# A change to a kernel

A Trainium2 kernel in Tile. Each change is traced through the code before it is run; then its result is given, and at the end why.

## The inputs

The reference program's inputs, by name, type and shape:

~~~text
x: float32 [8, 512, 512]
ctx_1024: float32 [8, 77, 512]
L0_xattn_Wq: float32 [512, 512]
L0_xattn_bq: float32 [512]
L0_xattn_Wk: float32 [512, 512]
L0_xattn_bk: float32 [512]
L0_xattn_Wv: float32 [512, 512]
L0_xattn_bv: float32 [512]
L0_xattn_Wo: float32 [512, 512]
L0_xattn_bo: float32 [512]
L0_ffn_ln1_weight: float32 [512]
L0_ffn_ln1_bias: float32 [512]
L0_ffn_ln2_weight: float32 [512]
L0_ffn_ln2_bias: float32 [512]
L0_ffn_qkv_weight: float32 [768, 512]
L0_ffn_proj_weight: float32 [512, 512]
L0_ffn_router_weight: float32 [512, 8]
L0_ffn_moe_w1: float32 [8, 512, 1024]
L0_ffn_moe_w2: float32 [8, 1024, 512]
~~~

## The kernel

This version passes the check below. Parts that the changes do not touch are left out, as marked.

~~~python
from contextlib import ExitStack
import concourse.bass as bass
import concourse.tile as tile
from concourse import mybir
from concourse._compat import with_exitstack
from concourse.masks import make_identity
F32 = mybir.dt.float32
FR = mybir.dt.float32r
I32 = mybir.dt.int32
AF = mybir.ActivationFunctionType
ALU = mybir.AluOpType
AX = mybir.AxisListType
PSUM = bass.MemoryType.PSUM
DRAM = bass.MemoryType.DRAM
P = 128
D = 512
C = D // P
S = 8
L = 512
NB = L // P
NT = S * NB
SK = 77
HPC = 4
HK = HPC * SK
KCH = 103
KOFF = (0, 103, 205)
G = 4
QKV = 768
QH = QKV // 2
LAGS = dict(ao=2, z=-1, cross=-5, z2=6, q=-1, sc=0, so=2, route=6, log=6, pl=7, s0=8, s1=8, at=1, n1=-5, n2=2, nz=-2, nz2=5, load=-6, soon=2, from_=25, per=2, tight=0, t0=30)
E = 8
F = 1024
FC = F // P
CAP = 1280
J = CAP // P
EPS = 1e-5
SCALE = 32.0 ** -0.5
NEG = -1.0e30
ZW = D + E
@with_exitstack
# ... lines 41 to 45 left out
):
    nc = tc.nc
    v, act, gp, pe = nc.vector, nc.scalar, nc.gpsimd, nc.tensor
    const = ctx.enter_context(tc.tile_pool(name="const", bufs=1))
    dram = ctx.enter_context(tc.tile_pool(name="dram", bufs=1, space=DRAM))
    zbuf = dram.tile([S * L, ZW], F32, name="zbuf")
    xbbuf = dram.tile([S * L, D], F32, name="xbbuf")
    obuf = dram.tile([S, P, C, 2, L], F32, name="obuf")
    vbuf = dram.tile([S, SK, 2, D], F32, name="vbuf")
    ident = const.tile([P, P], F32, name="ident")
    make_identity(nc, ident)
    ones_f = const.tile([P, P], F32, name="ones_f")
    gp.memset(ones_f, 1.0)
    ones = const.tile([P, P], FR, name="ones")
    v.tensor_copy(ones, ones_f)
    before_f = const.tile([P, P], F32, name="before_f")
# ... lines 62 to 65 left out
    before = const.tile([P, P], FR, name="before")
    v.tensor_copy(before, before_f)
    mhalf = const.tile([P, 2, NB], F32, name="mhalf")
    gp.memset(mhalf, -0.5)
    vecs = []
    def vec(ap, name):
        t = const.tile([P, C], F32, name=name)
        vecs.append((t, ap))
        return t
    bq_s, bk_s = vec(bq, "bq_s"), vec(bk, "bk_s")
    l1w, l1b = vec(ln1w, "l1w"), vec(ln1b, "l1b")
    l2w, l2b = vec(ln2w, "l2w"), vec(ln2b, "l2b")
    gidx = const.tile([P, E * J], I32, name="gidx")
    sidx = const.tile([P, E * J], I32, name="sidx")
    cnt = const.tile([P, E], I32, name="cnt")
    def passes(out, hi_l, lo_l, hi_r, lo_r, first, last, pin=False):
        ins = pe.matmul(out, hi_l, hi_r, start=first, stop=False)
        if pin:
            tc.keep_in_program_order(ins)
        pe.matmul(out, hi_l, lo_r, start=False, stop=False)
        pe.matmul(out, lo_l, hi_r, start=False, stop=last)
    def split(hi, lo, src, hi_eng, lo_eng):
        (hi_eng.copy if hi_eng is act else hi_eng.tensor_copy)(hi, src)
        lo_eng.tensor_tensor(lo, src, hi, ALU.subtract)
    def minus_mean_r(pool, mv, r):
        t = pool.tile(list(r.shape), F32, name="nmr")
        gp.tensor_tensor(t, mv[:, :, 0:1].rearrange("p t o -> p (t o)"), r, ALU.mult)
        gp.tensor_scalar(t, t, -1.0, None, ALU.mult)
        return t
    def load_weight(raws, hi, lo, w, n, tag="raw"):
        for c in range(C):
            raw = raws.tile([P, QKV], F32, name="raw", tag=tag)
            nc.sync.dma_start(out=raw[:, 0:n], in_=w[c * P : (c + 1) * P, :])
            split(hi[:, c, :], lo[:, c, :], raw[:, 0:n], act, v)
    with ExitStack() as st1:
        px = st1.enter_context(tc.tile_pool(name="a_x", bufs=2))
        pxt = st1.enter_context(tc.tile_pool(name="a_xt", bufs=2))
        pwq = st1.enter_context(tc.tile_pool(name="a_wq", bufs=1))
        pkt = st1.enter_context(tc.tile_pool(name="a_kt", bufs=1))
        pd0 = st1.enter_context(tc.tile_pool(name="a_d0", bufs=1))
        wts = st1.enter_context(tc.tile_pool(name="a_w", bufs=1))
        ps_t = st1.enter_context(tc.tile_pool(name="a_ps_t", bufs=2, space=PSUM))
        wq_h = pwq.tile([P, C, D], FR, name="wq_h")
        wq_l = pwq.tile([P, C, D], FR, name="wq_l")
        identr = wts.tile([P, P], FR, name="identr")
        v.tensor_copy(identr, ident)
        cmask_f = wts.tile([P, HPC, SK], F32, name="cmask_f")
        gp.memset(cmask_f, 0.0)
# ... lines 114 to 117 left out
        cmask = wts.tile([P, HK], FR, name="cmask")
        v.tensor_copy(cmask, cmask_f.rearrange("p j k -> p (j k)"))
        bo_s = pkt.tile([P, D], F32, name="bo_s")
        kT = pkt.tile([P, C, S * SK], F32, name="kT")
        kdiag = [
            p.tile([P, 2, C, HPC, SK], FR, name=f"kdiag{i}") for i, p in enumerate((pd0, wts))
        ]
        vdiag = [
            p.tile([KCH, 2, 3, C, P], FR, name=f"vdiag{i}") for i, p in enumerate((pd0, wts))
        ]
        for t in kdiag:
            gp.memset(t.bitcast(F32), 0.0)
        for t in vdiag:
            gp.memset(t.bitcast(F32), 0.0)
        xs, xTs, qs, pTs, scs = {}, {}, {}, {}, {}
        def load_x(s):
            x4 = px.tile([P, NB, D], F32, name="x4")
            nc.sync.dma_start(
                out=x4, in_=x[s * L : (s + 1) * L, :].rearrange("(t p) d -> p t d", p=P)
            )
            xs[s] = [x4]
        def stats_x(s, t):
            if t == 0:
                xs[s].append(px.tile([P, NB, 2], F32, name="mv"))
            st = px.tile([P, 6], F32, name="st")
            v.bn_stats(st, xs[s][0][:, t, :])
            v.bn_aggr(xs[s][1][:, t, :], st)
        def norm_x(s):
            mv = xs[s].pop()
            r = px.tile([P, NB], F32, name="r")
            gp.tensor_scalar(r, mv[:, :, 1:2].rearrange("p t o -> p (t o)"), EPS, None, ALU.add)
            gp.tensor_tensor(r, r, mhalf[:, 0, :], ALU.pow)
            xs[s] += [r, minus_mean_r(px, mv, r)]
            xTs[s] = pxt.tile([P, 2, C, L], FR, name="xT")
        def transpose_x(s, t):
            x4, r, nmr = xs[s]
            xn = px.tile([P, D], F32, name="xn")
            gp.tensor_scalar(
                xn, x4[:, t, :], r[:, t : t + 1], nmr[:, t : t + 1], ALU.mult, ALU.add
            )
            tps = ps_t.tile([P, C, P], F32, name="tp")
            for c in range(C):
                pe.transpose(tps[:, c, :], xn[:, c * P : (c + 1) * P], ident)
            ts = slice(t * P, (t + 1) * P)
            split(xTs[s][:, 0, :, ts], xTs[s][:, 1, :, ts], tps, act, v)
            gp.tensor_tensor(x4[:, t, :], x4[:, t, :], bo_s, ALU.add)
            if t == NB - 1:
                nc.sync.dma_start(
                    out=xbbuf[s * L : (s + 1) * L, :].rearrange("(t p) d -> p t d", p=P), in_=x4
                )
        with ExitStack() as st0:
            kp = st0.enter_context(tc.tile_pool(name="k_w", bufs=1))
            kr = st0.enter_context(tc.tile_pool(name="k_r", bufs=4))
            kv2 = st0.enter_context(tc.tile_pool(name="k_v", bufs=2))
            ps_k = st0.enter_context(tc.tile_pool(name="k_ps", bufs=2, space=PSUM))
            ps_v = st0.enter_context(tc.tile_pool(name="k_psv", bufs=2, space=PSUM))
            wk_h = kp.tile([P, C, D], FR, name="wk_h")
            wk_l = kp.tile([P, C, D], FR, name="wk_l")
            ct_h = kp.tile([P, C, S * SK], FR, name="ct_h")
            ct_l = kp.tile([P, C, S * SK], FR, name="ct_l")
            wv_h = kp.tile([P, C, D], FR, name="wv_h")
            wv_l = kp.tile([P, C, D], FR, name="wv_l")
            def take(hi, lo, src, n, c):
                raw = kr.tile([P, S * SK], F32, name="raw")
                nc.sync.dma_start(out=raw[:, 0:n], in_=src[c * P : (c + 1) * P, :])
                split(hi[:, c, :], lo[:, c, :], raw[:, 0:n], act, v)
            for c in range(C):
                take(ct_h, ct_l, ctxT, S * SK, c)
# ... lines 186 to 190 left out
            bv_s = kp.tile([P, D], F32, name="bv_s")
            nc.sync.dma_start(out=bv_s, in_=bv.partition_broadcast(P))
            nc.sync.dma_start(out=bo_s, in_=bo.partition_broadcast(P))
            load_x(0)
            for c in range(C):
                take(wq_h, wq_l, Wq, D, c)
            load_x(1)
            for m2 in range(C // 2):
                ms = (2 * m2, 2 * m2 + 1)
                kps = {m: ps_k.tile([P, 2, 512], F32, name="kps") for m in ms}
                for c in range(C):
                    for m in ms:
                        ws = slice(m * P, (m + 1) * P)
                        for h in range(2):
                            cols = slice(h * HK, (h + 1) * HK)
                            passes(
                                kps[m][:, h, 0:HK], wk_h[:, c, ws], wk_l[:, c, ws],
                                ct_h[:, c, cols], ct_l[:, c, cols], c == 0, c == C - 1,
                            )
# ... lines 210 to 214 left out
            for s in range(S):
                vps = ps_v.tile([SK, D], F32, name="vps")
                ks = slice(s * SK, (s + 1) * SK)
                for c in range(C):
                    passes(
# ... lines 220 to 222 left out
                raw = kr.tile([P, S * SK], F32, name="raw")
                vf = raw[:SK, 0:D]
                v.tensor_tensor(vf, vps, bv_s[:SK, :], ALU.add)
                vr = kv2.tile([SK, 2, D], FR, name="vr")
                split(vr[:, 0, :], vr[:, 1, :], vf, act, gp)
                nc.sync.dma_start(out=vbuf[s], in_=vr.bitcast(F32))
        p5, p4, p2, p3 = (
            st1.enter_context(tc.tile_pool(name=f"a_{n}", bufs=n, reuse_waits="tile"))
            for n in (5, 4, 2, 3)
        )
        ps_s = st1.enter_context(tc.tile_pool(name="a_ps_s", bufs=2, space=PSUM, reuse_waits="tile"))
        ps_m = st1.enter_context(tc.tile_pool(name="a_ps_m", bufs=2, space=PSUM, reuse_waits="tile"))
        def keys(s, j):
            kd = kdiag[s % 2]
            rows = slice(32 * j, 32 * j + 32)
            split(
                kd[rows, 0, :, j, :], kd[rows, 1, :, j, :],
                kT[rows, :, s * SK : (s + 1) * SK], act, gp,
            )
        def values(s):
            vd = vdiag[s % 2]
            for i in range(3):
                for j in range(HPC):
                    own = max(KOFF[i], i * KCH)
                    a, b = max(own, j * SK), min(KOFF[i] + KCH, (j + 1) * SK)
                    if a < b:
                        for hl in range(2):
                            nc.sync.dma_start(
                                out=vd[a - KOFF[i] : b - KOFF[i], hl, i, :, 32 * j : 32 * j + 32]
                                .bitcast(F32),
                                in_=vbuf[s, a - j * SK : b - j * SK, hl, :].rearrange(
                                    "k (c d) -> k c d", c=C
                                )[:, :, 32 * j : 32 * j + 32],
                            )
        def queries(s, m):
            qps = ps_m.tile([P, L], F32, name="mm")
            ws = slice(m * P, (m + 1) * P)
            for c in range(C):
                passes(
                    qps, wq_h[:, c, ws], wq_l[:, c, ws], xTs[s][:, 0, c, :], xTs[s][:, 1, c, :],
                    c == 0, c == C - 1,
                )
            q = p5.tile([P, 2, L], FR, name="q")
            act.activation(q[:, 0, :], qps, AF.Identity, bias=bq_s[:, m : m + 1])
            v.scalar_tensor_tensor(
                q[:, 1, :], qps, bq_s[:, m : m + 1], q[:, 0, :], ALU.add, ALU.subtract
            )
            qs[s, m] = q
        def scores(s, c, tp):
            q, kd = qs[s, c], kdiag[s % 2]
            kc = [kd[:, hl, c, :, :].rearrange("p j k -> p (j k)") for hl in range(2)]
            sps = ps_s.tile([P, 2, 512], F32, name="sps")
            for k in range(2):
                t = 2 * tp + k
                ts = slice(t * P, (t + 1) * P)
                if t == 0:
                    pe.matmul(sps[:, k, 0:HK], identr, cmask, start=True, stop=False)
                passes(sps[:, k, 0:HK], q[:, 0, ts], q[:, 1, ts], kc[0], kc[1], t > 0, True)
            sv = sps[:, :, 0:HK].rearrange("p k (j n) -> p k j n", n=SK)
            mx = p3.tile([P, 2, HPC], F32, name="mx")
            v.tensor_reduce(mx, sv, AX.X, ALU.max)
            gp.tensor_scalar(mx, mx, -SCALE, None, ALU.mult)
            sc = p4.tile([P, 2, HPC, SK], F32, name="sc")
            sm = p4.tile([P, 2, HPC], F32, name="sm")
            for k in range(2):
                for j in range(HPC):
                    act.activation(
                        sc[:, k, j, :], sps[:, k, j * SK : (j + 1) * SK], AF.Exp,
                        bias=mx[:, k, j : j + 1], scale=SCALE,
                        accum_out=sm[:, k, j : j + 1] if tp else None,
                    )
            scs[s, c, tp] = sc, sm
        def normalise_p(s, c, tp):
            sc, sm = scs[s, c, tp]
            if tp == 0:
                v.tensor_reduce(sm, sc, AX.X, ALU.add)
            v.reciprocal(sm, sm)
            gp.tensor_tensor(
                sc, sc, sm.unsqueeze(3).to_broadcast([P, 2, HPC, SK]), ALU.mult
            )
        def transpose_p(s, c, tp):
            if tp == 0:
                pTs[s, c] = p2.tile([KCH, 2, 3, L], FR, name="pT")
            pT, sc = pTs[s, c], scs.pop((s, c, tp))[0]
            for k in range(2):
                t = 2 * tp + k
                scf = sc[:, k, :, :].rearrange("p j n -> p (j n)")
                tps = ps_t.tile([P, C, P], F32, name="tp")
                for i in range(3):
                    pe.transpose(tps[:KCH, i, :], scf[:, KOFF[i] : KOFF[i] + KCH], ident)
                ts = slice(t * P, (t + 1) * P)
                split(pT[:, 0, :, ts], pT[:, 1, :, ts], tps[:KCH, 0:3, :], act, v)
        def attend(s, c):
            pT, vd = pTs.pop((s, c)), vdiag[s % 2]
            ops = ps_m.tile([P, L], F32, name="mm")
            for i in range(3):
                passes(
                    ops, vd[:, 0, i, c, :], vd[:, 1, i, c, :], pT[:, 0, i, :], pT[:, 1, i, :],
                    i == 0, i == 2,
                )
            o = p3.tile([P, 2, L], FR, name="o")
            split(o[:, 0, :], o[:, 1, :], ops, act, v)
            nc.sync.dma_start(out=obuf[s, :, c, :, :], in_=o.bitcast(F32))
        def unit(h):
            return h // 8, h // 2 % 4, h % 2
        H = S * C * 2
        for h in range(-14, H + 3):
            if 0 <= h < H:
                scores(*unit(h))
            if 0 <= h - 1 < H:
                normalise_p(*unit(h - 1))
            if 0 <= h - 2 < H:
                transpose_p(*unit(h - 2))
            if 0 <= h - 3 < H and h % 2 == 0:
                attend(*unit(h - 3)[:2])
            for s in range(S):
                d = h - 8 * s
                if d == -14 and s > 1:
                    load_x(s)
                if -12 <= d < -8:
                    stats_x(s, d + 12)
                if d == -9:
                    norm_x(s)
                if -8 <= d < -4:
                    transpose_x(s, d + 8)
                if -6 <= d < -2:
                    keys(s, d + 6)
                if d == -3:
                    values(s)
                if d in (-4, -2, 0, 2):
                    queries(s, d // 2 + 2)
    with ExitStack() as st2:
        def pool(name, bufs, **kw):
            return st2.enter_context(
                tc.tile_pool(name=name, bufs=bufs, reuse_waits="tile", **kw)
            )
# ... lines 359 to 371 left out
        phid = pool("b_hid", 9)
        ps_t = pool("b_ps_t", 2, space=PSUM)
        ps_m = pool("b_ps_m", 4, space=PSUM)
        ps_r = pool("b_ps_r", 1, space=PSUM)
        ps_i = pool("b_ps_i", 1, space=PSUM)
        wo_h = pwo.tile([P, C, D], FR, name="wo_h")
        wo_l = pwo.tile([P, C, D], FR, name="wo_l")
        load_weight(p4, wo_h, wo_l, Wo, D, "pr")
        def in_columns(b):
            t = pz.tile([P, D], F32, name="z").rearrange("p (c n) -> p c n", c=C)
            v.tensor_copy(t, b.unsqueeze(2).to_broadcast([P, C, P]))
            return t
        bc = in_columns(l1b)
        wqkv_h = pwqkv.tile([P, C, QKV], FR, name="wqkv_h")
        wqkv_l = pwqkv.tile([P, C, QKV], FR, name="wqkv_l")
        bps = [ps_m.tile([P, D], F32, name="mm") for _ in range(2)]
        for c in range(C):
            raw = p4.tile([P, QKV], F32, name="raw", tag="pr")
# ... lines 390 to 394 left out
            for h in range(2):
                pe.matmul(
                    bps[h][:, 0:QH], bc[:, c, :], raw[:, h * QH : (h + 1) * QH],
                    start=(c == 0), stop=(c == C - 1),
                )
        qb = pwqkv.tile([64, 2, QH], FR, name="qb")
        gp.memset(qb.bitcast(F32), 0.0)
        for h in range(2):
            hi = p4.tile([P, QH], FR, name="hi", tag="pr")
# ... lines 404 to 406 left out
        taken = wp.tile([P, E], FR, name="taken")
        gp.memset(taken.bitcast(F32), 0.0)
        idps = ps_i.tile([P, E * J], F32, name="idps")
        wpr_h = wp.tile([P, C, D], FR, name="wpr_h")
        wpr_l = wp.tile([P, C, D], FR, name="wpr_l")
        wrt = wp.tile([P, C, E], F32, name="wrt")
        rb = wp.tile([P, E], F32, name="rb")
        lsb = wp.tile([P, S, NB, E], F32, name="lsb")
        tok1 = wp.tile([P, S, NB], F32, name="tok1")
        first = wp.tile([P, NB, E], F32, name="first")
        ebase = wp.tile([P, NB, E], F32, name="ebase")
        col = wp.tile([P, P], F32, name="col")
        def prepare_later_steps():
            load_weight(p4, wpr_h, wpr_l, projT, D, "pr")
            nc.sync.dma_start(out=wrt, in_=router.rearrange("(c p) d -> p c d", p=P))
            bps = ps_r.tile([P, NB, E], F32, name="lps")
            bc = in_columns(l2b)
            for c in range(C):
                pe.matmul(
                    bps[:, 0, :], bc[:, c, :], wrt[:, c, :], start=(c == 0), stop=(c == C - 1)
                )
# ... lines 428 to 430 left out
            tok_i = wp.tile([P, S, NB], I32, name="tok_i")
            gp.iota(tok_i, pattern=[[L, S], [P, NB]], base=1, channel_multiplier=1)
            v.tensor_copy(tok1, tok_i)
            int8s = wp.tile([P, NB, E], I32, name="int8s")
# ... lines 435 to 437 left out
            col_i = wp.tile([P, P], I32, name="col_i")
            gp.iota(col_i, pattern=[[1, P]], base=0, channel_multiplier=0)
            v.tensor_copy(col, col_i)
        def transposed(src):
            tps = ps_t.tile([P, C, P], F32, name="tp")
            for c in range(C):
                ins = pe.transpose(tps[:, c, :], src[:, c * P : (c + 1) * P], ident)
                if c == 0:
                    tc.keep_in_program_order(ins)
            return tps
        HS = S // 2
        tiles = [(s, 0) for s in range(HS)]
# ... lines 450 to 453 left out
        kvs = {}
        ress, hids, zs, qs, scs, aos, z2s, mvs, rs = ({} for _ in range(9))
        def add_stats(key, k, ps, dst):
            if k % 2 == 0:
                mvs[key, k // 2] = psm.tile([P, 2, 2], F32, name=f"mv{key}")
            mv = mvs[key, k // 2][:, k % 2, :]
            v.scalar_tensor_tensor(dst, ps, 1.0, dst, ALU.mult, ALU.add, accum_out=mv[:, 0:1])
            v.tensor_scalar(mv[:, 0:1], mv[:, 0:1], -1.0 / D, None, ALU.mult)
            act.activation(ps, dst, AF.Square, bias=mv[:, 0:1], accum_out=mv[:, 1:2])
        def load(k):
            s, t = tiles[k]
            r0 = s * L + t * P
            res = pres.tile([P, D], F32, name="res")
            nc.sync.dma_start(out=res, in_=xbbuf[r0 : r0 + P, :])
            oT = pot.tile([P, C, 2, P], FR, name="oT")
            nc.sync.dma_start(out=oT.bitcast(F32), in_=obuf[s, :, :, :, t * P : (t + 1) * P])
            ress[k] = res, oT
        def cross_out(k):
            res, oT = ress[k]
            wps = ps_m.tile([P, D], F32, name="mm")
            for c in range(C):
                passes(
                    wps, oT[:, c, 0, :], oT[:, c, 1, :], wo_h[:, c, :], wo_l[:, c, :],
                    c == 0, c == C - 1, c == 0,
                )
            add_stats(1, k, wps, res)
        def norm1(u):
            mv = mvs.pop((1, u))
            var = mv[:, :, 1:2].rearrange("p t o -> p (t o)")
            r = psm.tile([P, 2, 2], F32, name="r")
            gp.tensor_scalar(r[:, 0, :], var, 1.0 / D, EPS, ALU.mult, ALU.add)
            gp.tensor_scalar(r[:, 1, :], var, (1.0 + EPS) / D, EPS * EPS, ALU.mult, ALU.add)
            gp.tensor_tensor(r, r, mhalf[:, :, 0:2], ALU.pow)
            nmr = psm.tile([P, 2, 2], F32, name="nmr1")
            mean = mv[:, :, 0:1].rearrange("p t o -> p o t")
            gp.tensor_tensor(nmr, r, mean.to_broadcast([P, 2, 2]), ALU.mult)
            rs[1, u] = r, nmr
        def norm_z(k):
            r, nmr = rs[1, k // 2]
            u = k % 2
            hid = phid.tile([P, D], F32, name="hid")
            z = pz.tile([P, D], F32, name="z")
            for i, dst in ((1, z), (0, hid)):
                act.activation(
                    dst, ress[k][0], AF.Identity, bias=nmr[:, i, u : u + 1],
                    scale=r[:, i, u : u + 1],
                )
            hids[k] = hid
            zs[k] = z
        def turn_z(k):
            hl = pz.tile([P, 2, C, P], FR, name="zThl")
            split(hl[:, 0], hl[:, 1], transposed(zs.pop(k)), act, v)
            zs[k] = hl
        def queries(k):
            s, t = tiles[k]
            hl = zs.pop(k)
            if s == 0:
                kvs[t] = pkv.tile([P, S, G, 64], F32, name="kv")
            q = pq.tile([P, G, 32, HPC], F32, name="q")
            for h in range(2):
                qps = ps_m.tile([P, D], F32, name="mm")
                cols = slice(h * QH, (h + 1) * QH)
                ins = pe.matmul(qps[:, 0:QH], ones[0:64, :], qb[:, h, :], start=True, stop=False)
                tc.keep_in_program_order(ins)
                for c in range(C):
                    passes(
                        qps[:, 0:QH], hl[:, 0, c, :], hl[:, 1, c, :],
                        wqkv_h[:, c, cols], wqkv_l[:, c, cols], False, c == C - 1,
                    )
                qv = qps[:, 0:QH].rearrange("p (g x) -> p g x", g=2)
                gs = slice(2 * h, 2 * h + 2)
                act.copy(
                    q[:, gs].rearrange("p g d j -> p g j d"),
                    qv[:, :, 0:128].rearrange("p g (j d) -> p g j d", d=32),
                )
                act.copy(kvs[t][:, s, gs, :], qv[:, :, 128:192])
            qs[k] = q
        def scores(k):
            s, t = tiles[k]
            n = s + 1
            q = qs.pop(k)
            sc = p3.tile([P, G, S, HPC], F32, name="sc")
            for g in range(G):
                pr = p4.tile([P, S, 32, HPC], F32, name="pr")
                gp.tensor_tensor(
                    pr[:, 0:n],
                    q[:, g].unsqueeze(1).to_broadcast([P, n, 32, HPC]),
                    kvs[t][:, 0:n, g, 0:32].unsqueeze(3).to_broadcast([P, n, 32, HPC]),
                    ALU.mult,
                )
                v.tensor_reduce(
                    sc[:, g, 0:n, :], pr[:, 0:n].rearrange("p n d j -> p n j d"), AX.X, ALU.add
                )
            scv = sc[:, :, 0:n, :]
            by_key = scv.rearrange("p g n j -> p g j n")
            mx = p2.tile([P, G, HPC], F32, name="mx")
            v.tensor_reduce(mx, by_key, AX.X, ALU.max)
            v.tensor_tensor(scv, scv, mx.unsqueeze(2).to_broadcast([P, G, n, HPC]), ALU.subtract)
            act.activation(scv, scv, AF.Exp, scale=SCALE)
            sm = p2.tile([P, G, HPC], F32, name="sm")
            v.tensor_reduce(sm, by_key, AX.X, ALU.add)
            v.reciprocal(sm, sm)
            v.tensor_tensor(scv, scv, sm.unsqueeze(2).to_broadcast([P, G, n, HPC]), ALU.mult)
            scs[k] = sc
        def attend(k):
            s, t = tiles[k]
            n = s + 1
            sc = scs.pop(k)
            ao = p2.tile([P, G, HPC, 32], F32, name="ao")
            for g in range(G):
                pr = p4.tile([P, S, HPC, 32], F32, name="pr")
                (v if g == 3 and n > 5 else gp).tensor_tensor(
                    pr[:, 0:n],
                    kvs[t][:, 0:n, g, 32:64].unsqueeze(2).to_broadcast([P, n, HPC, 32]),
                    sc[:, g, 0:n, :].unsqueeze(3).to_broadcast([P, n, HPC, 32]),
                    ALU.mult,
                )
                v.tensor_reduce(
                    ao[:, g], pr[:, 0:n].rearrange("p n j d -> p j d n"), AX.X, ALU.add
                )
            aos[k] = ao
        def turn_ao(k):
            ao = aos.pop(k)
            tps = ps_t.tile([P, C, P], F32, name="tp")
            for g in range(G):
                ins = pe.transpose(tps[:, g, :], ao[:, g].rearrange("p j d -> p (j d)"), ident)
                if g == 0:
                    tc.keep_in_program_order(ins)
            aT = p2.tile([P, 2, C, P], FR, name="aT")
            split(aT[:, 0], aT[:, 1], tps, act, v)
            aos[k] = aT
        def self_out(k):
            aT, hid, res = aos.pop(k), hids[k], ress.pop(k)[0]
            hps = ps_m.tile([P, D], F32, name="mm")
            for c in range(C):
# ... lines 589 to 597 left out
        def norm2(u):
            mv = mvs.pop((2, u))
            r = psm.tile([P, 2], F32, name="r2")
            gp.tensor_scalar(
                r, mv[:, :, 1:2].rearrange("p t o -> p (t o)"), 1.0 / D, EPS, ALU.mult, ALU.add
            )
            gp.tensor_tensor(r, r, mhalf[:, 0, 0:2], ALU.pow)
            nmr = psm.tile([P, 2], F32, name="nmr2")
            gp.tensor_tensor(nmr, r, mv[:, :, 0:1].rearrange("p t o -> p (t o)"), ALU.mult)
            rs[2, u] = r, nmr
        def norm_z2(k):
            s, t = tiles[k]
            r, nmr = rs[2, k // 2]
            u = k % 2
            z = p2.tile([P, D], F32, name="z2")
            act.activation(
                z, hids.pop(k), AF.Identity, bias=nmr[:, u : u + 1], scale=r[:, u : u + 1]
            )
            r0 = s * L + t * P
            nc.sync.dma_start(out=zbuf[r0 : r0 + P, 0:D], in_=z)
            z2s[k] = z
        def turn_z2(k):
            zT = p2.tile([P, C, P], F32, name="zT")
            act.copy(zT, transposed(z2s.pop(k)))
            z2s[k] = zT
        def logits(k):
            s, t = tiles[k]
            zT = z2s.pop(k)
            lps = ps_r.tile([P, E], F32, name="lps")
            for c in range(C):
                ins = pe.matmul(
                    lps, zT[:, c, :], wrt[:, c, :], start=(c == 0), stop=(c == C - 1)
                )
                if c == 0:
                    tc.keep_in_program_order(ins)
            v.tensor_tensor(lsb[:, s, t, :], lps, rb, ALU.add)
        routed = {}
        def small(name, *shape):
            return p2.tile([P, NB, *shape], F32, name=name)
        def over_e(a):
            return a.unsqueeze(2).to_broadcast([P, NB, E])
        def route(s):
            lps = lsb[:, s]
# ... lines 641 to 646 left out
            oh = p2.tile([P, 2, NB, E], F32, name="oh")
# ... lines 648 to 657 left out
            took = p2.tile([P, NB, E], FR, name="took")
            prev = p2.tile([P, NB, E], FR, name="prev")
# ... lines 660 to 665 left out
        def places(s):
            oh, m2, took, prev = routed[s]
            mm = ps_m.tile([P, D], F32, name="mm")
            rflat = mm[:, 0 : NB * E]
            rps = rflat.rearrange("p (t e) -> p t e", e=E)
            pe.matmul(rflat, before, took.rearrange("p t e -> p (t e)"), start=True, stop=False)
            pe.matmul(rflat, ones, prev.rearrange("p t e -> p (t e)"), start=False, stop=True)
            full, place = small("full", E), small("place", E)
            v.tensor_scalar(full, rps, float(CAP), float(4 * E * CAP), ALU.is_ge, ALU.mult)
            v.tensor_tensor(place, rps, ebase, ALU.add)
            v.tensor_tensor(place, place, full, ALU.add)
            tmp = p2.tile([P, 2, NB, E], F32, name="tmp")
            v.tensor_tensor(tmp, oh, place.unsqueeze(1).to_broadcast([P, 2, NB, E]), ALU.mult)
            pl = p2.tile([P, 2, NB], F32, name="pl")
            v.tensor_reduce(pl, tmp, AX.X, ALU.add)
            pl_i = p2.tile([P, 2, NB], I32, name="pl_i")
            v.tensor_copy(pl_i, pl)
            at_i = p2.tile([P, 2, 2, NB], I32, name="at_i")
            v.tensor_scalar(at_i[:, 0], pl_i, P - 1, None, ALU.bitwise_and)
            v.tensor_scalar(at_i[:, 1], pl_i, 7, None, ALU.logical_shift_right)
            at = p2.tile([P, 2, 2, NB], F32, name="at")
            v.tensor_copy(at, at_i)
            e2, pk = small("e2"), p2.tile([P, 2, NB], F32, name="pk")
            act.activation(e2, m2, AF.Exp)
# ... lines 690 to 693 left out
            weighted = p2.tile([P, 2, NB, E], F32, name="weighted")
# ... lines 695 to 701 left out
            )
            routed[s] = at
        def slots(s, k):
            at = routed[s]
            dif = p1.tile([P, NB, P], F32, name="dif")
            for t in range(NB):
                act.activation(
                    dif[:, t, :], col, AF.Abs, bias=at[:, 0, k, t : t + 1], scale=-1.0
                )
            to_row = p2.tile([P, NB, P], FR, name="to_row")
            act.activation(to_row, dif, AF.Relu, bias=ones_f[:, 0:1], scale=-1.0)
            to_tile = p2.tile([P, NB, E * J], FR, name="to_tile")
            sel = p1.tile([P, NB, E * J], F32, name="sel")
            v.tensor_tensor(
                sel, at[:, 1, k, :].unsqueeze(2).to_broadcast([P, NB, E * J]),
                col[:, 0 : E * J].unsqueeze(1).to_broadcast([P, NB, E * J]), ALU.is_equal,
            )
# ... lines 719 to 721 left out
            for t in range(NB):
                pe.matmul(
                    idps, to_row[:, t, :], to_tile[:, t, :],
                    start=(s == 0 and k == 0 and t == 0),
                    stop=(s == S - 1 and k == 1 and t == NB - 1),
                )
        for i in range(-6, NT + 11):
            def at_lag(f, lag):
                if 0 <= i + lag < NT:
                    f(i + lag)
            def at_pair(f, lag):
                if 0 <= i + lag < NT and (i + lag) % 2 == 1:
                    f((i + lag) // 2)
            g = LAGS
            def sooner(k):
                return max(0, min(g["soon"], (k - g["from_"]) // g["per"]))
            def at_z2(f, lag):
                for k in range(NT):
                    if k + lag - sooner(k) == i:
                        f(k)
            def at_batch(f, lag):
                for k in range(NT):
                    if tiles[k][1] == NB - 1 and k + lag - sooner(k) - (g["tight"] if k>=g["t0"] else 0) == i:
                        f(tiles[k][0])
            at_lag(load, -g["load"])
# ... lines 747 to 751 left out
            at_z2(turn_z2, g["z2"])
            at_lag(queries, -g["q"])
            at_lag(scores, -g["sc"])
            at_lag(self_out, -g["so"])
            at_z2(logits, g["log"])
            at_batch(route, g["route"])
            at_batch(places, g["pl"])
            at_batch(lambda s: slots(s, 0), g["s0"])
            at_batch(lambda s: slots(s, 1), g["s1"])
            at_lag(attend, -g["at"])
            at_pair(norm1, -g["n1"])
            at_pair(norm2, -g["n2"])
            at_lag(norm_z, -g["nz"])
            at_z2(norm_z2, g["nz2"])
        cps = ps_r.tile([P, E], F32, name="lps")
        pe.matmul(cps, ones, taken, start=True, stop=True)
        v.tensor_copy(cnt, cps)
        ids = p1.tile([P, E * J], F32, name="ids")
        none = p1.tile([P, E * J], F32, name="none")
# ... lines 771 to 776 left out
    with ExitStack() as st3:
        def pool(name, bufs, **kw):
            return st3.enter_context(
                tc.tile_pool(name=name, bufs=bufs, reuse_waits="tile", **kw)
            )
# ... lines 782 to 786 left out
        p4 = pool("c_4", 4)
        ps_t = pool("c_ps_t", 2, space=PSUM)
        ps_h = pool("c_ps_h", 2, space=PSUM)
        ps_y = pool("c_ps_y", 4, space=PSUM)
        NP = 2 * P
# ... lines 792 to 798 left out
        zg = [p1.tile([P, 2, ZW], F32, name=f"zg{i}") for i in range(3)]
        xe = [px.tile([P, 2, C, NP], FR, name=f"xe{i}") for i in range(3)]
        def place_of(e, g):
            return 2 if g % 2 else (e + g // 2) % 2 if g == 0 else e % 2
        def gather(e, g):
            for i in range(2):
                c0 = e * J + 2 * g + i
                gp.indirect_dma_start(
                    out=zg[place_of(e, g)][:, i, :], out_offset=None, in_=zbuf[:, :],
                    in_offset=bass.IndirectOffsetOnAxis(ap=gidx[:, c0 : c0 + 1], axis=0),
                )
        def prepare(e, g):
            src, dst = zg[place_of(e, g)], xe[place_of(e, g)]
            f = p1.tile([P, C, NP], F32, name="xf")
            for c2 in range(2):
                tps = ps_t.tile([P, 2, NP], F32, name="tp")
                for k in range(2):
                    c = 2 * c2 + k
                    for i in range(2):
                        ins = pe.transpose(
                            tps[:, k, i * P : (i + 1) * P], src[:, i, c * P : (c + 1) * P], ident
                        )
                        if c + i == 0:
                            tc.keep_in_program_order(ins)
                    act.activation(
                        f[:, c, :], tps[:, k, :], AF.Identity,
                        bias=l2b[:, c : c + 1], scale=l2w[:, c : c + 1],
                    )
                cs = slice(2 * c2, 2 * c2 + 2)
                split(dst[:, 0, cs, :], dst[:, 1, cs, :], f[:, cs, :], v, gp)
        def load_weights(e):
            wpool = wsets[e % 2]
            w1h = wpool[0].tile([P, FC, C, P], FR, name="w1h")
            w1l = wpool[1].tile([P, FC, C, P], FR, name="w1l")
            w2h = wpool[2].tile([P, FC, D], FR, name="w2h")
            w2l = wpool[3].tile([P, FC, D], FR, name="w2l")
            w1v = w1[e].rearrange("(c p) f -> p c f", p=P)
            def kept(ins):
                if e > 0:
                    tc.keep_in_program_order(ins)
            def steps():
                for f in range(FC):
                    raw = raws.tile([P, C, P], F32, name="raw")
# ... lines 842 to 845 left out
                for f in range(FC):
                    raw = raws.tile([P, D], F32, name="raw")
                    nc.sync.dma_start(out=raw, in_=w2[e, f * P : (f + 1) * P, :])
                    kept(act.copy(w2h[:, f], raw))
                    (v if e > 0 else gp).tensor_tensor(w2l[:, f], raw, w2h[:, f], ALU.subtract)
                    yield
            return (w1h, w1l, w2h, w2l), steps()
        def pair(e, g, ws, ahead, steps=()):
            steps = iter(steps)
            w1h, w1l, w2h, w2l = ws
            z, xs = zg[place_of(e, g)], xe[place_of(e, g)]
            rg = p2.tile([P, 2, D], F32, name="rg")
            for i in range(2):
# ... lines 859 to 864 left out
            for f2 in range(FC // 2):
                hps = ps_h.tile([P, 2, NP], F32, name="hps")
                for k in range(2):
                    f = 2 * f2 + k
                    for c in range(C):
                        passes(
                            hps[:, k, :], w1h[:, f, c, :], w1l[:, f, c, :],
                            xs[:, 0, c, :], xs[:, 1, c, :], c == 0, c == C - 1,
                        )
                hf = p2.tile([P, 2, NP], F32, name="hf")
                tc.keep_in_program_order(act.activation(hf, hps, AF.Gelu_apprx_tanh))
                h = p4.tile([P, 2, 2, NP], FR, name="h")
                split(h[:, 0], h[:, 1], hf, v, v)
                hs.append(h)
                next(steps, None)
            for eg in ahead:
                prepare(*eg)
            for _ in range(FC // 2):
                next(steps, None)
            ys = [ps_y.tile([P, D], F32, name="yps") for _ in range(2)]
            for i in range(2):
                cs = slice(i * P, (i + 1) * P)
                for f in range(FC):
                    h, k = hs[f // 2], f % 2
# ... lines 889 to 904 left out
        def single(e, g, ws):
            w1h, w1l, w2h, w2l = ws
            z, xs = zg[place_of(e, g)], xe[place_of(e, g)]
            c0 = e * J + 2 * g
            rg = p2.tile([P, 2, D], F32, name="rg")
# ... lines 910 to 913 left out
            hps = [ps_y.tile([P, D], F32, name="yps") for _ in range(2)]
            hfs = [p2.tile([P, C, P], F32, name="hf") for _ in range(2)]
            hs = [p4.tile([P, 2, C, P], FR, name="h") for _ in range(2)]
            ys = ps_y.tile([P, D], F32, name="yps")
            def fc1(k, cs):
                for c in cs:
                    fs = slice(C * k, C * k + C)
                    passes(
                        hps[k], xs[:, 0, c, 0:P], xs[:, 1, c, 0:P],
                        w1h[:, fs, c, :], w1l[:, fs, c, :], c == 0, c == C - 1, True,
                    )
            def turn(k):
                tps = ps_t.tile([P, C, P], F32, name="tp")
                for c in range(C):
                    ins = pe.transpose(tps[:, c, :], hfs[k][:, c, :], ident)
                    if c == 0:
                        tc.keep_in_program_order(ins)
                split(hs[k][:, 0], hs[k][:, 1], tps, act, v)
            def fc2(k, cs):
                for c in cs:
                    f = C * k + c
                    passes(
                        ys, hs[k][:, 0, c, :], hs[k][:, 1, c, :], w2h[:, f, :], w2l[:, f, :],
                        f == 0, f == FC - 1, True,
                    )
# ... lines 939 to 956 left out
            )
        ws, steps = load_weights(0)
        for _ in steps:
            pass
        gather(0, 0)
        prepare(0, 0)
        for e in range(E):
            gather(e, 1)
            nxt, steps = load_weights(e + 1) if e + 1 < E else (None, ())
            pair(e, 0, ws, [(e, 1)], steps)
            gather(e, 2)
            if e + 1 < E:
# ... lines 969 to 980 left out
def kernel(**inputs):
# ... lines 982 to 985 left out
    def chunks(t):
        return t.reshape(C, P).T
    X, N = "L0_xattn_", "L0_ffn_"
# ... lines 989 to 1002 left out
    arrays, args = {}, []
    for name, t in given:
        t = _np.ascontiguousarray(t)
        arrays[f"in_{name}_dram"] = t
        args.append(
            nc.dram_tensor(f"in_{name}_dram", t.shape, F32, kind="ExternalInput").ap()
        )
    args.append(nc.dram_tensor("out_dram", (S * L, D), F32, kind="ExternalOutput").ap())
# ... lines 1011 to 1015 left out
~~~

## The check

Each version is built for the chip and then run in the instruction-level simulator with its race detector on. The run must end, and the outputs must be finite and agree with the reference within bounds. A version can fail by a data race, a semaphore race, a deadlock, NaN or inf, wrong values, a read of memory that it has not written, or a refusal by the build. The simulator fills memory that was never written with NaN and refuses most reads of bytes that still belong to an earlier tile. Tile gives a tile its slot at its first write; tiles of one tag take their slots in the order in which the code first writes them, while other ready work may be reordered; a deadlock over slots is found when the kernel is built. The race detector takes semaphore waits and drains, with what follows from them, as order. Queue order serves between TensorE's matmuls and transposes, except in the row-tile case below; on another engine it does not order a compute instruction's write after an earlier compute instruction's read, whatever the distance. It also counts as data races, when nothing orders them, two engines on one PSUM bank and 32-partition quadrant, reads included; two matmuls from different row tiles of one tiling mode into one bank and quadrant; and two Pool instructions in which different Q7 cores both read or both write the same 16 partitions, the cores being counted from each operand's start partition. A wait on an engine's compute instruction covers its earlier compute instructions. Most reads of SBUF or PSUM bytes last written under another tensor's name are refused, padding included.

## Change 1, to the kernel above

~~~diff
--- before.py
+++ after.py
@@ -34,6 +34,12 @@
 CAP = 1280
 J = CAP // P
 EPS = 1e-5
+T_MX, T_EXP, T_SUM, T_NP = 0.25, 0.55, 1.0, 1.3
+T_TR, T_SP = (1.65, 1.72), (1.75, 1.9)
+T_AT, T_O = 2.1, 0.5
+T_Q, T_Q2, T_SQ = -1.75, -1.2, -0.95
+T_LOAD, T_STAT, T_NORM, T_VAL = -20, -16.5, -12.6, -4.5
+T_XN, T_XT, T_XR, T_KEY = -11.9, -10.15, -9.9, -6.4
 SCALE = 32.0 ** -0.5
 NEG = -1.0e30
 ZW = D + E
@@ -129,7 +135,7 @@
             gp.memset(t.bitcast(F32), 0.0)
         for t in vdiag:
             gp.memset(t.bitcast(F32), 0.0)
-        xs, xTs, qs, pTs, scs = {}, {}, {}, {}, {}
+        xs, xns, xTs, qs, pTs, scs, tpss, oss = ({} for _ in range(8))
         def load_x(s):
             x4 = px.tile([P, NB, D], F32, name="x4")
             nc.sync.dma_start(
@@ -149,17 +155,22 @@
             gp.tensor_tensor(r, r, mhalf[:, 0, :], ALU.pow)
             xs[s] += [r, minus_mean_r(px, mv, r)]
             xTs[s] = pxt.tile([P, 2, C, L], FR, name="xT")
-        def transpose_x(s, t):
+        def scale_x(s, t):
             x4, r, nmr = xs[s]
             xn = px.tile([P, D], F32, name="xn")
             gp.tensor_scalar(
                 xn, x4[:, t, :], r[:, t : t + 1], nmr[:, t : t + 1], ALU.mult, ALU.add
             )
+            xns[s, t] = xn
+        def turn_x(s, t):
+            xn = xns.pop((s, t))
             tps = ps_t.tile([P, C, P], F32, name="tp")
             for c in range(C):
                 pe.transpose(tps[:, c, :], xn[:, c * P : (c + 1) * P], ident)
             ts = slice(t * P, (t + 1) * P)
             split(xTs[s][:, 0, :, ts], xTs[s][:, 1, :, ts], tps, act, v)
+        def store_x(s, t):
+            x4 = xs[s][0]
             gp.tensor_tensor(x4[:, t, :], x4[:, t, :], bo_s, ALU.add)
             if t == NB - 1:
                 nc.sync.dma_start(
@@ -254,14 +265,17 @@
                                     "k (c d) -> k c d", c=C
                                 )[:, :, 32 * j : 32 * j + 32],
                             )
-        def queries(s, m):
-            qps = ps_m.tile([P, L], F32, name="mm")
+        def queries(s, m, half):
+            if half == 0:
+                qs[s, m] = ps_m.tile([P, L], F32, name="mm")
             ws = slice(m * P, (m + 1) * P)
-            for c in range(C):
+            for c in (2 * half, 2 * half + 1):
                 passes(
-                    qps, wq_h[:, c, ws], wq_l[:, c, ws], xTs[s][:, 0, c, :], xTs[s][:, 1, c, :],
-                    c == 0, c == C - 1,
-                )
+                    qs[s, m], wq_h[:, c, ws], wq_l[:, c, ws],
+                    xTs[s][:, 0, c, :], xTs[s][:, 1, c, :], c == 0, c == C - 1,
+                )
+        def split_q(s, m):
+            qps = qs[s, m]
             q = p5.tile([P, 2, L], FR, name="q")
             act.activation(q[:, 0, :], qps, AF.Identity, bias=bq_s[:, m : m + 1])
             v.scalar_tensor_tensor(
@@ -278,10 +292,16 @@
                 if t == 0:
                     pe.matmul(sps[:, k, 0:HK], identr, cmask, start=True, stop=False)
                 passes(sps[:, k, 0:HK], q[:, 0, ts], q[:, 1, ts], kc[0], kc[1], t > 0, True)
+            scs[s, c, tp] = sps
+        def largest(s, c, tp):
+            sps = scs[s, c, tp]
             sv = sps[:, :, 0:HK].rearrange("p k (j n) -> p k j n", n=SK)
             mx = p3.tile([P, 2, HPC], F32, name="mx")
             v.tensor_reduce(mx, sv, AX.X, ALU.max)
             gp.tensor_scalar(mx, mx, -SCALE, None, ALU.mult)
+            scs[s, c, tp] = sps, mx
+        def exps(s, c, tp):
+            sps, mx = scs[s, c, tp]
             sc = p4.tile([P, 2, HPC, SK], F32, name="sc")
             sm = p4.tile([P, 2, HPC], F32, name="sm")
             for k in range(2):
@@ -292,26 +312,30 @@
                         accum_out=sm[:, k, j : j + 1] if tp else None,
                     )
             scs[s, c, tp] = sc, sm
-        def normalise_p(s, c, tp):
+        def sums(s, c, tp):
             sc, sm = scs[s, c, tp]
             if tp == 0:
                 v.tensor_reduce(sm, sc, AX.X, ALU.add)
             v.reciprocal(sm, sm)
+        def normalise_p(s, c, tp):
+            sc, sm = scs[s, c, tp]
             gp.tensor_tensor(
                 sc, sc, sm.unsqueeze(3).to_broadcast([P, 2, HPC, SK]), ALU.mult
             )
-        def transpose_p(s, c, tp):
-            if tp == 0:
+        def transpose_p(s, c, tp, k):
+            sc = scs[s, c, tp][0]
+            scf = sc[:, k, :, :].rearrange("p j n -> p (j n)")
+            tps = ps_t.tile([P, C, P], F32, name="tp")
+            for i in range(3):
+                pe.transpose(tps[:KCH, i, :], scf[:, KOFF[i] : KOFF[i] + KCH], ident)
+            tpss[s, c, tp, k] = tps
+        def split_p(s, c, tp, k):
+            if tp == 0 and k == 0:
                 pTs[s, c] = p2.tile([KCH, 2, 3, L], FR, name="pT")
-            pT, sc = pTs[s, c], scs.pop((s, c, tp))[0]
-            for k in range(2):
-                t = 2 * tp + k
-                scf = sc[:, k, :, :].rearrange("p j n -> p (j n)")
-                tps = ps_t.tile([P, C, P], F32, name="tp")
-                for i in range(3):
-                    pe.transpose(tps[:KCH, i, :], scf[:, KOFF[i] : KOFF[i] + KCH], ident)
-                ts = slice(t * P, (t + 1) * P)
-                split(pT[:, 0, :, ts], pT[:, 1, :, ts], tps[:KCH, 0:3, :], act, v)
+            pT, tps = pTs[s, c], tpss.pop((s, c, tp, k))
+            t = 2 * tp + k
+            ts = slice(t * P, (t + 1) * P)
+            split(pT[:, 0, :, ts], pT[:, 1, :, ts], tps[:KCH, 0:3, :], act, v)
         def attend(s, c):
             pT, vd = pTs.pop((s, c)), vdiag[s % 2]
             ops = ps_m.tile([P, L], F32, name="mm")
@@ -320,37 +344,49 @@
                     ops, vd[:, 0, i, c, :], vd[:, 1, i, c, :], pT[:, 0, i, :], pT[:, 1, i, :],
                     i == 0, i == 2,
                 )
+            oss[s, c] = ops
+        def store_o(s, c):
+            ops = oss.pop((s, c))
             o = p3.tile([P, 2, L], FR, name="o")
             split(o[:, 0, :], o[:, 1, :], ops, act, v)
             nc.sync.dma_start(out=obuf[s, :, c, :, :], in_=o.bitcast(F32))
-        def unit(h):
-            return h // 8, h // 2 % 4, h % 2
         H = S * C * 2
-        for h in range(-14, H + 3):
-            if 0 <= h < H:
-                scores(*unit(h))
-            if 0 <= h - 1 < H:
-                normalise_p(*unit(h - 1))
-            if 0 <= h - 2 < H:
-                transpose_p(*unit(h - 2))
-            if 0 <= h - 3 < H and h % 2 == 0:
-                attend(*unit(h - 3)[:2])
-            for s in range(S):
-                d = h - 8 * s
-                if d == -14 and s > 1:
-                    load_x(s)
-                if -12 <= d < -8:
-                    stats_x(s, d + 12)
-                if d == -9:
-                    norm_x(s)
-                if -8 <= d < -4:
-                    transpose_x(s, d + 8)
-                if -6 <= d < -2:
-                    keys(s, d + 6)
-                if d == -3:
-                    values(s)
-                if d in (-4, -2, 0, 2):
-                    queries(s, d // 2 + 2)
+        steps = []
+        def at(time, f, *args):
+            steps.append((time, len(steps), f, args))
+        for h in range(H):
+            s, c, tp = u = h // 8, h // 2 % 4, h % 2
+            at(h, scores, *u)
+            at(h + T_MX, largest, *u)
+            at(h + T_EXP, exps, *u)
+            at(h + T_SUM, sums, *u)
+            at(h + T_NP, normalise_p, *u)
+            for k in range(2):
+                at(h + T_TR[k], transpose_p, *u, k)
+                at(h + T_SP[k], split_p, *u, k)
+            if tp == 1:
+                at(h + T_AT, attend, s, c)
+                at(h + T_AT + T_O, store_o, s, c)
+            else:
+                at(h + T_Q, queries, s, c, 0)
+                at(h + T_Q2, queries, s, c, 1)
+                at(h + T_SQ, split_q, s, c)
+        for s in range(S):
+            b = 8 * s
+            if s > 1:
+                at(b + T_LOAD, load_x, s)
+            for t in range(NB):
+                at(b + T_STAT + t, stats_x, s, t)
+                at(b + T_XN + 2 * t, scale_x, s, t)
+                at(b + T_XT + 2 * t, turn_x, s, t)
+                at(b + T_XR + 2 * t, store_x, s, t)
+                at(b + T_KEY + t, keys, s, t)
+            at(b + T_NORM, norm_x, s)
+            at(b + T_VAL, values, s)
+        steps.sort(key=lambda x: x[:2])
+        with tc.manual_schedule():
+            for time, _, f, args in steps:
+                f(*args)
     with ExitStack() as st2:
         def pool(name, bufs, **kw):
             return st2.enter_context(
~~~

### Trace

1. The diff, hunk by hunk.
   - Timing constants `T_MX` to `T_KEY` are added.
   - The dicts `xns`, `tpss` and `oss` are added.
   - `transpose_x` becomes `scale_x` (tag `xn`), `turn_x` (PSUM tag `tp`, SBUF `xT`) and `store_x` (in place on `x4`, then a DMA to `xbbuf`).
   - `queries` splits into two halves over `c`, both into one `mm` tile, followed by `split_q` (tag `q`).
   - `scores` splits into `scores` (`sps`), `largest` (`mx`) and `exps` (`sc`, `sm`).
   - `normalise_p` splits into `sums` and `normalise_p`. `transpose_p` splits into a per-`k` transpose and `split_p` (`tp`, `pT`).
   - `attend` splits into `attend` (`mm`) and `store_o` (`o`, `obuf`).
   - The loop over `h` becomes a list of timed steps, sorted and issued under `tc.manual_schedule()`.

2. Are the new names set before use? `qs[s, m]` is a PSUM tile after `queries` half 0, and the unchanged line `qs[s, m] = q` replaces it in `split_q`. For s=0, c=0 the times are -1.75, -1.2 and -0.95, with `scores` at 0. `scs` goes sps, (sps, mx), (sc, sm) at h, h+0.25 and h+0.55; `sums` at h+1.0 unpacks (sc, sm). `xs[s]` is [x4], gains `mv` at -16.5, and `norm_x` at -12.6 pops it and adds r and nmr. `scale_x` at -11.9 then unpacks three items. `eight` dicts match eight names. No name is missing.

3. Accumulation flags. Half 0 runs c=0,1 and half 1 runs c=2,3. `c == 0` starts and `c == C - 1` stops, so each group starts once and stops once. Another matmul may fall between the halves, but it goes to another `mm`, `sps` or `tp` tile; two live PSUM tiles do not share a bank, so its start clears bits elsewhere. The Trainium skill's page on PSUM says that a first matmul clears bits over its own 2 KiB bank only. The group survives the gap.

4. Slots of `tp`, two buffers. For a unit h, `transpose_p` k=0 comes at h+1.65 and k=1 at h+1.72; `split_p` follows at h+1.75 and h+1.9. `turn_x` falls at fraction .85 (8s-10.15+2t), between the two splits. It takes the slot that k=0 gave back at .75 and splits within its own step. The next k=0 at .65 finds both slots free. Every needed release is earlier in the order.

5. Slots of `mm`, two buffers. Queries hold one from even+0.25 to even+1.05. `attend` holds one from odd+2.1 to odd+2.6, which modulo 2 is 1.1 to 1.6. There is never more than one waiting on its reader. `sps` lives from h to h+0.55 with two slots, so h+1 and h+2 find theirs free.

6. SBUF tags of the attention part. `q` (5) is written at h-0.95 and last read by `scores` at h+1. `sc` and `sm` (4) live within h+0.55 to h+1.72. `pT` (2) is first written at h+1.75 for even h and read by `attend` at h+3.1. `o` (3) is written and stored in one step. `xT` (2): the first write for s is `turn_x(s,0)` at 8s-10.15, and the last read of s-2 is `queries(s-2,3,1)` at 8(s-2)+6-1.2 = 8s-11.2, which is earlier. `xn` (2): t is read at -10.15+2t, while t+2 is written at -7.9+2t. All of these fit.

7. `kdiag` and `vdiag` are fixed tiles. `keys(s, 0)` at 8s-6.4 follows the last `scores(s-2)` at 8s-9. `values(s)` at 8s-4.5 follows `attend(s-2,3)` at 8(s-2)+7+2.1 = 8s-6.9. `keys(s,3)` at 8s-3.4 precedes `scores` at 8s. The data order holds, and Tile supplies the waits.

8. Slots of `x4`: `px` has `bufs=2`. `load_x(0)` and `load_x(1)` take both before the timed list. `load_x(2)` is at 16-20 = -4. Who reads the slot of `x4(0)` last? `store_x(0, 3)` at -9.9+6 = -3.9, with `gp.tensor_tensor(x4[:, t, :], ...)` and then `nc.sync.dma_start(out=xbbuf[...], in_=x4)`. So the load is sorted before the last access of the tile whose slot it must take.

9. Is this only the first trip? In general `load_x(s)` is at 8s-20 and `store_x(s-2,3)` at 8(s-2)-3.9 = 8s-19.9. For s=3 it is 4 against 4.1, and for s=7 it is 36 against 36.1. It recurs for every s from 2 to 7. In the old loop the load stood at 8s-14 and the last `transpose_x(s-2,3)` at 8s-21, so the release came seven steps ahead of it; that margin is gone.

10. Can something else let the load through? The key `x[:2]` sorts by time first, so 0.1 decides. Both the load of x4(2) and the store of x4(0) are `nc.sync` DMAs, on one queue. A tile's release depends on all its accessors, so x4(2)'s first write must wait for the store to `xbbuf` to be complete. In the order given, that store sits behind the load on the same queue, and the load waits for it. The free scheduler could have run the store ahead, but the steps run inside `with tc.manual_schedule():`, whose name and sorted list point to the written order being kept. Its body is not printed; if it only sets preferences, the store could pass the load.

11. Other `px` tags: `mv(s)` is first written at 8s-16.5, after `norm_x(s-2)` at 8s-28.6. `r(s)` and `nmr` at 8s-12.6 follow `scale_x(s-2,3)` at 8s-21.9. `st` is used within its step. Only `x4` is out of order. The omitted line ranges do not touch `px` accesses in this stage's timed list.

12. Weighing: values, accumulation groups and PSUM slots close. The one fault is `T_LOAD = -20` against `T_XR + 6 = -3.9` with two `x4` slots: from s=2 the load needs a slot that only a later instruction on its own queue frees. Under a kept order this is a cycle over slots that the build finds first, before any value is computed. The forecast is a deadlock.

Verdict before the run: it deadlocks (chance of passing: 14 in 100).

### Result

The version deadlocked.

~~~text
DeadlockException: Deadlock detected!
Tile x4_606 (needed by I-607, InstDMACopy from kernel.py::141) is waiting for a slot of tag 'x4' (without tag= or offset=, a tile's tag is its name) of pool 'a_x' (bufs=2); all of that tag's slots are held by x4_208, x4_226.
If the tiles on a line above must be live at the same time, raise bufs= for their tag or give some of them another tag.
  line 1047, in kernel: with tile.TileContext(nc, schedule_with_timeline_sim=True) as tc:
~~~

## Trying a fix

Steps 8 to 10 found it: `x4_606` is the tile of `load_x(2)` at -4, and `x4_208` and `x4_226` are those of `load_x(0)` and `load_x(1)`, with `bufs=2`. `T_LOAD` must lie above -19.9, where `store_x(s-2,3)` falls, and below `T_STAT`, -16.5.

~~~diff
--- before.py
+++ after.py
@@ -39,5 +39,5 @@
 T_AT, T_O = 2.1, 0.5
 T_Q, T_Q2, T_SQ = -1.75, -1.2, -0.95
-T_LOAD, T_STAT, T_NORM, T_VAL = -20, -16.5, -12.6, -4.5
+T_LOAD, T_STAT, T_NORM, T_VAL = -19, -16.5, -12.6, -4.5
 T_XN, T_XT, T_XR, T_KEY = -11.9, -10.15, -9.9, -6.4
 SCALE = 32.0 ** -0.5
~~~

With `T_LOAD = -19`, `load_x(s)` stands at 8s-19, after `store_x(s-2,3)` at 8s-19.9 and before `stats_x(s,0)` at 8s-16.5, for every s from 2 to 7. For s=2 that is -3 against -3.9 and -0.5. No tile or byte is added. The risk is a second slot cycle that the first one hid, but the recounted lifetimes of `xn`, `tp`, `mm`, `sps`, `pT` and `xT` all fit, so a pass is expected. Chance of passing: 88 in 100.

The patched version passed the check.

The run confirms the later load cures the slot cycle for the check; the patched version was not run on a chip. It gives up one time unit of the load's lead, from 3.5 to 2.5 before `stats_x(s,0)`, and keeps the rest of the change. "must lie above -19.9" is too strict: on equal times `x[:2]` keeps the order of appending, which puts `store_x(s-2,3)` before the load and the load before `stats_x(s,0)`.

## Why change 1 failed

The rule is the stated build check over slots: once all of its tag's slots are held, the first write of a tile needs a slot that an earlier tile of its tag has given back, and a tile gives its slot back only after its last access. In an order that is kept, where both are on one queue, that last access has to come first. For `x4` it is the DMA to `xbbuf`, not the last read that feeds the transposes.

In the kernel before change 1 the load stood at 8s - 14 and the last `transpose_x(s-2, 3)` at 8s - 21, with no manual schedule.

On a chip. The build stops while the instructions are being ordered, so no program exists and nothing reaches a chip.

The trace in hindsight. Steps 8 and 9 decided it.

Step 10 rested on a guess, that the unprinted body of `tc.manual_schedule()` keeps the written order; the deadlock bears that out. Its further point, that load and store share the `nc.sync` queue, is true of the code, but the message names only slots, so that part is not shown by the run.

The patched version differs from the failing one only in `T_LOAD`, so its pass also shows that the slots of `tp`, `mm`, `sps`, `xT` and `xn`, closed in steps 4 to 6, gave no failure there.

To carry over. When a loop is turned into a hand-timed order under a manual schedule, check for each pool tag that the first write taking a reused slot sorts after the last access of the tile `bufs` generations earlier, reading in-place updates and store DMAs as accesses.
